# A change to a kernel

A Trainium2 kernel in raw Bass. Each change is traced through the code before it is run; then its result is given, and at the end why.

## The inputs

From the reference program:

~~~python
kernel_name = 'mk_seq_preln_d4_jaxref_r8_8fc7a2'
~~~

The reference program's inputs, by name, type and shape:

~~~text
L0_attn_x: float32 [4, 512, 128]
L0_attn_g1: float32 [128]
L0_attn_b1: float32 [128]
L0_attn_Wqkv_a: float32 [128, 384]
L0_attn_bqkv_a: float32 [384]
L0_attn_Wp_a: float32 [128, 128]
L0_attn_bp_a: float32 [128]
L0_attn_Wqkv_s: float32 [128, 384]
L0_attn_bqkv_s: float32 [384]
L0_attn_Wo_s: float32 [128, 128]
L0_attn_bo_s: float32 [128]
L0_attn_Wo: float32 [128, 128]
L0_attn_bo: float32 [128]
L0_attn_gm: float32 [128]
L0_attn_bm: float32 [128]
L0_attn_W1: float32 [128, 512]
L0_attn_b1m: float32 [512]
L0_attn_W2: float32 [512, 128]
L0_attn_b2m: float32 [128]
L0_ffn_gate_w: float32 [8, 128]
L0_ffn_experts_gate_up: float32 [8, 352, 128]
L0_ffn_experts_down: float32 [8, 128, 176]
L0_ffn_shared_gate_w: float32 [352, 128]
L0_ffn_shared_up_w: float32 [352, 128]
L0_ffn_shared_down_w: float32 [128, 352]
L0_ffn_shared_expert_gate_w: float32 [1, 128]
L1_attn_ln_g: float32 [128]
L1_attn_ln_b: float32 [128]
L1_attn_qkv_w: float32 [384, 128]
L1_attn_qkv_b: float32 [384]
L1_attn_gate_w: float32 [128, 128]
L1_attn_gate_b: float32 [128]
L1_attn_proj_w: float32 [128, 128]
L1_attn_proj_b: float32 [128]
L1_ffn_gate_w: float32 [16, 128]
L1_ffn_gate_bias: float32 [16]
L1_ffn_Wg: float32 [16, 64, 128]
L1_ffn_Wu: float32 [16, 64, 128]
L1_ffn_Wd: float32 [16, 128, 64]
L1_ffn_Ws_g: float32 [128, 128]
L1_ffn_Ws_u: float32 [128, 128]
L1_ffn_Ws_d: float32 [128, 128]
L2_attn_ln_w: float32 [128]
L2_attn_ln_b: float32 [128]
L2_attn_Wi: float32 [64, 128]
L2_attn_bi: float32 [64]
L2_attn_Wf: float32 [64, 128]
L2_attn_bf: float32 [64]
L2_attn_Wz: float32 [64, 128]
L2_attn_bz: float32 [64]
L2_attn_Wo: float32 [64, 128]
L2_attn_bo: float32 [64]
L2_attn_Wp: float32 [128, 64]
L2_attn_bp: float32 [128]
L2_ffn_W_fc: float32 [512, 128]
L2_ffn_W_proj: float32 [128, 512]
L3_attn_wq: float32 [128, 128]
L3_attn_bq: float32 [128]
L3_attn_wk: float32 [128, 128]
L3_attn_bk: float32 [128]
L3_attn_wv: float32 [128, 128]
L3_attn_bv: float32 [128]
L3_attn_wo: float32 [128, 128]
L3_attn_bo: float32 [128]
L3_ffn_router_w: float32 [128, 8]
L3_ffn_router_b: float32 [8]
L3_ffn_w1: float32 [8, 128, 512]
L3_ffn_b1: float32 [8, 512]
L3_ffn_gate: float32 [8, 512]
L3_ffn_w2: float32 [8, 512, 128]
L3_ffn_b2: float32 [8, 128]
L3_ffn_sw1: float32 [128, 256]
L3_ffn_sb1: float32 [256]
L3_ffn_sgate: float32 [256]
L3_ffn_sw2: float32 [256, 128]
L3_ffn_sb2: float32 [128]
L3_ffn_shared_weight: float32 []
L3_ffn_ln_g: float32 [128]
L3_ffn_ln_b: float32 [128]
~~~

## The kernel

This version passes the check below. Parts that the changes do not touch are left out, as marked.

~~~python
from contextlib import ExitStack
import numpy as np
import concourse.bass as bass
from concourse import mybir
F32 = mybir.dt.float32
BF16 = mybir.dt.bfloat16
ALU = mybir.AluOpType
ACT = mybir.ActivationFunctionType
AX = mybir.AxisListType
P = 128
B, L, D, H = 2, 512, 128, 16
E = D // H
NT = B * L // P
TPB = L // P
TOK = B * L
PASSES = 2
HALF = 512
VW = 32
PICK = 4 * E + 4
GROUPS = H // 4
SCALE = float(E) ** -0.5
NEG = -1e30
EPS = 1e-5
SPIKE_STEPS = 5
Q_PARTS = (0, 0, 1, 1, 0, 2)
K_PARTS = (0, 1, 0, 1, 2, 0)
STACK = 96
M_ROW = 96
MOE = {"L0": dict(blocks=14, experts=8, table=9, topk=2, glu=True),
# ... lines 30 to 168 left out
    n0 = MOE["L0"]["blocks"] * P
    gu = g["L0_ffn_experts_gate_up"]
    gate = padded(np.concatenate([gu[:, :176].reshape(-1, D), g["L0_ffn_shared_gate_w"]], 0).T, n0)
# ... lines 172 to 175 left out
    gate = np.concatenate([g["L1_ffn_Wg"].reshape(-1, D), g["L1_ffn_Ws_g"]], 0).T
# ... lines 177 to 199 left out
    last = (n - 1) // 4
# ... lines 201 to 205 left out
def program(nc, T, at, shapes, stop=99):
    with ExitStack() as ctx, ExitStack() as ctx_loop:
        def sb(name, shape, dt=F32):
            return ctx.enter_context(nc.sbuf_tensor(name, shape, dt))
        sems = {}
        def S(name):
            if name not in sems:
                sems[name] = phase["sems"].enter_context(nc.semaphore(name.replace(".", "_")))
            return sems[name]
        ONCE = {n: ctx.enter_context(nc.semaphore(n)) for n in
                ("rows_in", "cf_in", "cb_in", "ones_in", "wall_L0", "wall_L1", "wall_L2", "wall_L3",
                 "zero_in", "v_ready", "half_ready", "stack_zero", "q_zero")}
        PS = ctx.enter_context(nc.psum_tensor("PS", [P, 8, 512], F32))
        X = sb("X", [P, NT, D])
        A = sb("A", [P, NT, D])
        A2 = sb("A2", [P, NT, D])
        AT = sb("AT", [P, TOK])
        NTT = sb("NTT", [P, TOK])
        T0 = sb("T0", [P, TOK])
        T1 = sb("T1", [P, TOK])
        T2 = sb("T2", [P, TOK])
        T3 = sb("T3", [P, TOK])
        OT = sb("OT", [P, TOK])
        QS = sb("QS", [P, H, TOK], BF16)
        KS = sb("KS", [P, H, TOK], BF16)
        V = sb("V", [P, NT, H, VW])
        BIG = sb("BIG", [P, GROUPS, TOK])
        PR = sb("PR", [P, 8, 512])
# ... lines 234 to 243 left out
        GM = sb("GM", [P, NT])
# ... lines 245 to 247 left out
        small = sb("small", [P, 8, NT])
        MX = sb("MX", [P, 2, 16])
        MXR = sb("MXR", [P, 2, 16])
        MP = sb("MP", [P, 2, 4, 3, 4], BF16)
        MR = sb("MR", [48, 512], BF16)
        CW = sb("CW", [P, NT, 17])
        CWR = sb("CWR", [P, NT, 17])
        CP = sb("CP", [P, NT, 3, 17], BF16)
        b1g = sb("b1g", [P, 34, 2])
        GB = sb("GB", [P, PER_EXPERT, 2])
        CE = sb("CE", [P, NT])
        zero = sb("zero", [1, 512], BF16)
        vec = sb("vec", [P, 4])
        def parts_of(which, i):
            n = 3 * which + i
            return BIG[:, n // 2, :].bitcast(BF16)[:, (n % 2) * TOK:(n % 2 + 1) * TOK]
        def w(layer, name, a=0, b=None):
            o, n, r = at[layer][name]
            return WALL[layer][0:r, o + a:o + (n if b is None else b)]
        def cf(name, a=0, b=None):
            o, n, r = at["cf"][name]
            return CF[:, o + a:o + (n if b is None else b)]
        def cb(name):
            o, n, r = at["cb"][name]
            return CB[:, o:o + n]
# ... lines 273 to 277 left out
        def half(h):
            return slice(HALF * h, HALF * (h + 1))
        def tile(t):
            return slice(P * t, P * (t + 1))
        def bank(i, n=1):
            return PS[:, i, :] if n == 1 else PS[:, i:i + n, :].rearrange("p a b -> p (a b)")
        def tok(buf):
            return buf[:, :].rearrange("p (t d) -> p t d", t=NT)
        def flat(buf):
            return buf[:, :, :].rearrange("p t d -> p (t d)")
        with nc.Block() as once:
            @once.sync
            def _(sp):
# ... lines 291 to 300 left out
            def _(v):
                v.memset(QS[:, :, :].rearrange("p h t -> p (h t)").bitcast(F32), 0.0).then_inc(ONCE["q_zero"], 1)
            @once.gpsimd
            def _(g):
# ... lines 305 to 307 left out
                g.memset(V[:, :, :, :], 0.0).then_inc(ONCE["v_ready"], 1)
                g.wait_ge(ONCE["v_ready"], 1)
                g.memset(V[:, :, :, E], 1.0).then_inc(ONCE["v_ready"], 1)
        NORMS = {
# ... lines 312 to 315 left out
            "n1f": (X, False, [(A, AT, None)]),
            "n2": (X, True, [(A2, NTT, (w("L2", "ln_w"), w("L2", "ln_b")))]),
            "n2f": (X, False, [(A, AT, None)]),
# ... lines 319 to 325 stand in the diff
                if before:
                    before(hf)
                for t in range(TPB * hf, TPB * (hf + 1)):
                    v.bn_stats(stats[:, t, :], src[:, t, :]).then_inc(S("norm_stats"), 1)
                v.wait_ge(S("norm_stats"), NT * NORM_AT[k] + TPB * (hf + 1))
                for t in range(TPB * hf, TPB * (hf + 1)):
                    v.bn_aggr(moments[:, t, :], stats[:, t, :]).then_inc(S("norm_moments"), 1)
            def normed(dst, rstd, signal):
                for t in range(NT):
                    if t % TPB == 0:
                        v.wait_ge(S("norm_rstd"), 2 * NORM_AT[k] + t // TPB + 1)
                    v.tensor_scalar(dst[:, t, :], src[:, t, :], moments[:, t, 0:1], small[:, rstd, t:t + 1],
                                    ALU.subtract, ALU.mult).then_inc(S(k + signal), 1)
            if k == "n0":
                normed(A2, 5, "_second")
                normed(A, 1, "_first")
            else:
                if not second or len(turns) == 2:
# ... lines 344 to 355 stand in the diff
                    chain(g.tensor_scalar(small[:, 0, ts], var, EPS, None, ALU.add))
                if NORMS[k][1]:
                    chain(g.tensor_scalar(small[:, 4, ts], var, 1.0 + EPS, EPS * EPS, ALU.mult, ALU.add))
                if first:
                    last = g.tensor_tensor(small[:, 1, ts], small[:, 0, ts], small[:, 7, ts], ALU.pow)
                if NORMS[k][1]:
                    last = g.tensor_tensor(small[:, 5, ts], small[:, 4, ts], small[:, 7, ts], ALU.pow)
                last.then_inc(S("norm_rstd"), 1)
        def tensor_norm(pe, k):
            for s, (src, _, affine) in enumerate(NORMS[k][2]):
                for hf in range(2):
# ... lines 367 to 492 stand in the diff
        def score_1(pe, a, n):
            pl = plan(a)
            G, u = divmod(n, pl["units"])
# ... lines 496 to 498 left out
            if a == "a":
                first = G % TPB == 0
                pe.matmul(bank(b), cb("ident"), cb("mask_q0" if first else "mask_q"), start=True, stop=True, skip_group_check=True)
                for j in range(2):
                    h = 2 * u + j
                    lo = 1 if first else 0
                    last = pe.matmul(PS[:, b, 256 * j + 128 * lo:256 * (j + 1)], QS[0:STACK, h, tile(G)],
                                     KS[0:STACK, h, P * (G - 1 + lo):P * (G + 1)], start=False, stop=True,
                                     skip_group_check=True)
# ... lines 508 to 513 left out
        def max_1(v, a, n):
            pl = plan(a)
# ... lines 516 to 523 left out
        def max_parts(v, a, G, link):
            pl = plan(a)
# ... lines 526 to 528 left out
            m, left = MX[:, G % 2, :], MXR[:, G % 2, :]
# ... lines 530 to 532 left out
            else:
                m, left = (y.rearrange("p (t h) -> p t h", t=4) for y in (m, left))
# ... lines 535 to 549 left out
                    last = pe.transpose(out[0:12, tile(t)], mp[:, 12 * t:12 * (t + 1)], cb("ident"))
# ... lines 551 to 567 left out
        def score_2(pe, a, n):
            pl = plan(a)
# ... lines 570 to 590 left out
        def exp_2(act, a, n):
            pl = plan(a)
# ... lines 593 to 596 left out
        def values(pe, a, i):
            pl = plan(a)
# ... lines 599 to 614 left out
            else:
                bt, g = divmod(G, GROUPS)
                for j in range(4):
                    last = pe.matmul(PS[32 * j:32 * j + 32, 6, :], V[:, TPB * bt + k, 4 * g + j, :],
                                     PR[:, (i * per + j) % 8, :], start=(k == 0), stop=(k == 3),
                                     tile_position=(0, 32 * j))
            last.then_inc(S(a + ".pv"), 1)
# ... lines 622 to 627 stand in the diff
                bt, g = divmod(G, GROUPS)
                i = act.activation(BIG[:, g, half(bt)], bank(6), ACT.Copy)
            i.then_inc(S(a + ".out"), 1)
        def steps(a):
            pl = plan(a)
            n, u = 8 * pl["units"], pl["units"]
            for s in range(-pl["lead"], n):
                one = s + pl["lead"]
                turn = one // u - 1 if one % u == 2 and one >= u and one // u <= 8 else None
# ... lines 637 to 646 stand in the diff
                    turn_max(pe, a, turn)
                if s >= 0:
# ... lines 649 to 652 left out
        def scalar_softmax(act, a):
            pl = plan(a)
# ... lines 655 to 662 left out
        def vector_softmax(v, a, link):
            pl = plan(a)
            for n in range(8 * pl["units"]):
                max_1(v, a, n)
# ... lines 667 to 682 stand in the diff
                    h = 4 * g + j
                    last = pe.matmul(PS[:, i % 2, tile(j)], KS[0:STACK, h, tile(n)], QS[0:STACK, h, tile(n)],
# ... lines 685 to 710 left out
            for n in range(NT):
                if n % TPB < TPB - 1:
                    state(n)
                for g in range(GROUPS):
                    i = GROUPS * n + g + 1
                    if i < GROUPS * NT:
                        products(*divmod(i, GROUPS))
                    through(n, g)
        def vector_linear(v, a):
# ... lines 720 to 726 stand in the diff
                if n % TPB < TPB - 1:
                    v.wait_ge(S(a + ".state"), n - n // TPB + 1)
                    if n >= 1:
                        v.wait_ge(S(a + ".pv"), GROUPS * n)
                    v.tensor_tensor(SM[:, (n + 1) % 2, :], bank(4), cf("block"), ALU.mult
                                    ).then_inc(S(a + ".state_in"), 1)
                for g in range(GROUPS):
# ... lines 734 to 737 left out
                    v.tensor_tensor(PR[:, i % 4, :].rearrange("p (j q) -> p j q", j=4),
# ... lines 739 to 745 stand in the diff
                               ACT.Copy).then_inc(S(a + ".out"), 1)
        def tensor_gather(pe, a):
            pe.wait_ge(S(a + ".out"), 8)
            for hf in range(2):
                for t in range(TPB):
                    for g in range(GROUPS):
                        last = pe.matmul(PS[:, 2 * hf + t // 2, (t % 2) * 4 * PICK + g * PICK:
                                            (t % 2) * 4 * PICK + (g + 1) * PICK],
                                         BIG[:, g, tile(TPB * hf + t)], cf("pick"), start=True, stop=True,
                                         skip_group_check=True)
# ... lines 756 to 759 left out
                    last = pe.transpose(PS[:, 4 + hf, tile(t)], T3[:, tile(TPB * hf + t)], cf("ident"))
# ... lines 761 to 778 left out
        def scalar_gather(act, a):
            for hf in range(2):
                act.wait_ge(S(a + ".ot_turned"), hf + 1)
                act.activation(OT[:, half(hf)], bank(4 + hf), ACT.Copy).then_inc(S(a + ".ot"), 1)
        def tensor_back(pe, name, bias, lhs, rhs, depth=1, ready=None):
            for hf in range(2):
# ... lines 785 to 788 left out
                for t in range(TPB):
                    for k in range(depth):
                        last = pe.matmul(PS[:, 4 + hf, tile(t)], lhs(k, TPB * hf + t), rhs(k, TPB * hf + t),
# ... lines 792 to 803 stand in the diff
            gu, dn, t3 = T["in" + m], T["down" + m], 3 * c["table"]
# ... lines 805 to 827 left out
        def tensor_router(pe, m):
# ... lines 829 to 835 stand in the diff
        def tensor_experts(pe, m):
            c = MOE[m]
            units, t3, E1 = 2 * c["blocks"], 3 * c["table"], c["table"]
            tensor_router(pe, m)
            for hf in range(2):
                pe.matmul(bank(6 if hf == 0 else 5), zero[:, 0:P], zero[:, :], start=True, stop=True,
                          skip_group_check=True)
# ... lines 843 to 851 left out
            def front(n, q):
                s = (q // 2) % 2
                hf = q % 2
                if q % 2 == 0:
                    if isinstance(n, int):
                        pe.wait_ge(S(f"{m}.gu{s}"), 32 * (n // 4 + 1))
                    else:
                        i4, _ = n_parts[0]
# ... lines 860 to 911 left out
        def vector_experts(v, m, link):
            c = MOE[m]
            def unit(n, q):
# ... lines 915 to 918 left out
                src = PR[:, 2 + s, :]
# ... lines 920 to 959 left out
                    last = pe.transpose(PS[0:E1, 2 + hf, tile(t)], CW[:, TPB * hf + t, 0:E1], cf("ident"))
# ... lines 961 to 1016 left out
        def rank_of(v, link, s, n, k, before, out, scratch, scratch2):
            G = s.shape[1]
# ... lines 1019 to 1049 left out
        def vector_route(v, m, link):
# ... lines 1051 to 1070 left out
                link(v.tensor_tensor(sfc, sc, w("L1", "router1_b").unsqueeze(1).to_broadcast([P, NT, 16]), ALU.add))
# ... lines 1072 to 1121 left out
            n3 = 3 * E1
            cp = CPV(m).rearrange("p t (a e) -> p t a e", a=3)
            cw, left = CW[:, :, 0:E1], CWR[:, :, 0:E1]
# ... lines 1125 to 1139 left out
        def vector_add_experts(v, m, link, hf):
            v.wait_ge(S(m + ".down"), 2 * MOE[m]["blocks"] - 1 + hf)
            ts = slice(TPB * hf, TPB * (hf + 1))
# ... lines 1143 to 1153 left out
        def end_phase():
            phase["block"].close()
            numbers = sorted(x.num for x in sems.values())
            assert numbers == list(range(numbers[0], numbers[0] + len(numbers)))
# ... lines 1158 to 1163 stand in the diff
            sp.dma_start(flat(X), T["x"][bass.ds(pass_ * P, P), :]).then_inc(S("x_in"), 16)
            sync_stacks(sp, "a")
# ... lines 1166 to 1174 left out
        def _(g):
            chain = Link(g, S("gpsimd_chain"))
# ... lines 1177 to 1181 left out
        def _(act):
# ... lines 1183 to 1192 left out
            for m in range(4):
                for hf in range(2):
                    act.wait_ge(S("mlp.up"), 2 * m + hf + 1)
                    act.activation(BIG[:, m, half(hf)], bank((2 * m + hf) % 4), ACT.Gelu,
                                   bias=w("L0", "b1m", m, m + 1)).then_inc(S("mlp.gelu"), 1)
# ... lines 1198 to 1212 left out
        def _(v):
# ... lines 1214 to 1216 left out
            v.wait_ge(ONCE["cf_in"], 16)
# ... lines 1218 to 1222 left out
            link(v.tensor_scalar(flat(A2), bank(6, 2), w("L0", "bp_a"), None, ALU.add))
            vector_qk(v, "s", link)
            vector_linear(v, "s")
            vector_gather(v, "s", link)
# ... lines 1227 to 1236 stand in the diff
                v.wait_ge(ONCE["wall_L1"], 16)
                vector_norm(v, "n1", lambda hf: vector_add_experts(v, "L0", link, hf))
                vector_qk(v, "l", link)
# ... lines 1240 to 1246 stand in the diff
                    vector_add_experts(v, "L1", link, hf)
        @block.tensor
        def _(pe):
            pe.wait_ge(ONCE["cf_in"], 16)
            pe.wait_ge(ONCE["zero_in"], 1)
            tensor_norm(pe, "n0")
# ... lines 1253 to 1262 left out
            for hf in range(2):
                pe.wait_ge(S("s.ot"), hf + 1)
                pe.matmul(bank(6 + hf), w("L0", "Wo_s"), OT[:, half(hf)], start=True, stop=True
                          ).then_inc(S("s.proj"), 1)
# ... lines 1267 to 1273 stand in the diff
                    if n >= 4:
                        pe.wait_ge(S("mlp.gelu"), n - 3)
                    pe.matmul(bank(n % 4), w("L0", "W1", P * m, P * (m + 1)), T2[:, half(hf)],
                              start=True, stop=True).then_inc(S("mlp.up"), 1)
            pe.wait_ge(S("mlp.gelu"), 8)
# ... lines 1279 to 1281 left out
                tensor_norm(pe, "n0f")
                tensor_experts(pe, "L0")
            if stop > 2:
                tensor_norm(pe, "n1")
# ... lines 1286 to 1291 left out
                tensor_norm(pe, "n1f")
                tensor_experts(pe, "L1")
# ... lines 1294 to 1296 left out
        def _(sp):
# ... lines 1298 to 1302 left out
            for hf in range(2):
                sp.wait_ge(S("x_final"), hf + 1)
                sp.dma_start(T["out"][bass.ds(pass_ * P, P), half(hf)], flat(X)[:, half(hf)]
                             ).then_inc(S("out_done"), 16)
            sp.wait_ge(S("out_done"), 32)
# ... lines 1308 to 1331 stand in the diff
                    g.wait_ge(S("y_moments"), TPB * (hf + 1))
                    chain(g.tensor_scalar(small[:, 0, ts], moments[:, ts, 1], EPS, None, ALU.add))
# ... lines 1334 to 1336 left out
        def _(act):
            link = Link(act, S("scalar_chain"))
            if stop > 4:
                act.wait_ge(ONCE["wall_L2"], 16)
# ... lines 1341 to 1345 left out
                act.activation(T2[:, :], T2[:, :], ACT.Exp).then_inc(S("g.exp"), 1)
                act.wait_ge(S("g.c"), 1)
                act.activation(T3[:, half(1)], T3[:, half(0)], ACT.Tanh).then_inc(S("g.tanh"), 1)
            if stop > 5:
                scalar_norm(act, "n2f")
                for m in range(4):
                    for hf in range(2):
                        n = 2 * m + hf
                        act.wait_ge(S("spk.up"), n + 1)
# ... lines 1355 to 1360 stand in the diff
                scalar_qk(act, "f")
                scalar_softmax(act, "f")
# ... lines 1363 to 1368 left out
        def _(v):
# ... lines 1370 to 1373 left out
            if stop > 4:
# ... lines 1375 to 1386 left out
                v.tensor_tensor(T2[:, half(1)], lf, ms[:, 1:513], ALU.subtract).then_inc(S("g.arg"), 1)
# ... lines 1388 to 1390 left out
                v.tensor_tensor_scan(T3[:, half(0)], T2[:, half(1)], T2[:, half(0)], 0.0, ALU.mult, ALU.add
                                     ).then_inc(S("g.c"), 1)
# ... lines 1393 to 1399 stand in the diff
                                           in1=PR[:, n % 4, :], op0=ALU.max, op1=ALU.mult
                                           ).then_inc(S("spk.h"), 1)
                def spikes(hf):
                    v.wait_ge(S("spk.back"), hf + 1)
                    y, u = bank(4 + hf), T3[:, half(hf)]
                    m = [T0[:, half(hf)], T1[:, half(hf)]]
                    v.tensor_scalar(m[0], y, -1.0, None, ALU.mult).then_inc(S("spk.step"), 1)
                    v.wait_ge(S("spk.step"), SPIKE_STEPS * hf + 1)
                    for step in range(1, SPIKE_STEPS):
                        old, new = m[(step - 1) % 2], m[step % 2]
# ... lines 1410 to 1423 stand in the diff
            if stop > 6:
                v.wait_ge(ONCE["wall_L3"], 16)
                vector_norm(v, "n3", spikes)
                vector_qk(v, "f", link)
# ... lines 1428 to 1434 stand in the diff
                vector_experts_3(v, link)
                y = tok(T0)
                for hf in range(2):
                    v.wait_ge(S("L3.mixed"), 2 * L3_EXPERTS + hf + 1)
# ... lines 1439 to 1443 left out
                for hf in range(2):
                    v.wait_ge(S("y_rstd"), hf + 1)
                    for t in range(TPB * hf, TPB * (hf + 1)):
                        v.tensor_scalar(y[:, t, :], y[:, t, :], moments[:, t, 0:1], small[:, 1, t:t + 1],
                                        ALU.subtract, ALU.mult).then_inc(S("y_normed"), 1)
                    v.wait_ge(S("y_normed"), TPB * (hf + 1))
                    ts = slice(TPB * hf, TPB * (hf + 1))
                    scale = w("L3", "ln_g3").unsqueeze(1).to_broadcast([P, TPB, D])
                    link(v.tensor_tensor(y[:, ts, :], y[:, ts, :], scale, ALU.mult))
                    v.tensor_tensor(X[:, ts, :], X[:, ts, :], y[:, ts, :], ALU.add).then_inc(S("x_final"), 1)
            else:
                v.memset(vec[:, 3:4], 0.0).then_inc(S("x_final"), 2)
        @block.tensor
# ... lines 1457 to 1463 stand in the diff
                                         start=True, stop=True, tile_position=(0, 64 * b))
                    last.then_inc(S("g.proj"), 1)
                pe.wait_ge(S("g.h"), 1)
                tensor_back(pe, "g.back", "bp", lambda k, t: OT[64 * (t // TPB):64 * (t // TPB) + 64, tile(t % TPB)],
# ... lines 1468 to 1474 stand in the diff
                        pe.wait_ge(S("spk.h"), n - 3)
                    pe.matmul(bank(n % 4), w("L2", "W_fc", P * m, P * (m + 1)), AT[:, half(hf)],
                              start=True, stop=True).then_inc(S("spk.up"), 1)
# ... lines 1478 to 1483 stand in the diff
                tensor_softmax(pe, "f")
                tensor_gather(pe, "f")
# ... lines 1486 to 1488 left out
                tensor_norm(pe, "n3f")
                tensor_experts_3(pe)
        end_phase()
class Link:
    def __init__(self, eng, sem):
        self.eng, self.sem, self.n = eng, sem, 0
# ... lines 1495 to 1499 left out
def kernel(**inputs):
# ... lines 1501 to 1504 left out
    T = {n: nc.dram_tensor("in_" + n, a.shape, mybir.dt.from_np(a.dtype), kind="ExternalInput").ap()
         for n, a in arrays.items()}
    T = {n: ap.bitcast(BF16) if arrays[n].dtype == np.uint16 else ap for n, ap in T.items()}
    T["out"] = nc.dram_tensor("out", (PASSES * P, NT * D), F32, kind="ExternalOutput").ap()
# ... lines 1509 to 1512 left out
~~~

## The check

Each version is built for the chip and then run in the instruction-level simulator with its race detector on. The run must end, and the outputs must be finite and agree with the reference within bounds. A version can fail by a data race, a semaphore race, a deadlock, NaN or inf, wrong values, a read of memory that it has not written, or a refusal by the build. The simulator fills memory that was never written with NaN and refuses most reads of bytes that still belong to an earlier tile. The race detector takes semaphore waits and drains, with what follows from them, as order. Queue order serves between TensorE's matmuls and transposes, except in the row-tile case below; on another engine it does not order a compute instruction's write after an earlier compute instruction's read, whatever the distance. It also counts as data races, when nothing orders them, two engines on one PSUM bank and 32-partition quadrant, reads included; two matmuls from different row tiles of one tiling mode into one bank and quadrant; and two Pool instructions in which different Q7 cores both read or both write the same 16 partitions, the cores being counted from each operand's start partition. A wait on an engine's compute instruction covers its earlier compute instructions. Most reads of SBUF or PSUM bytes last written under another tensor's name are refused, padding included.

## Change 1, to the kernel above

~~~diff
--- before.py
+++ after.py
@@ -319,7 +319,12 @@
             "n3": (X, False, [(A, NTT, None)]),
             "n3f": (X, False, [(A, AT, None)]),
         }
-        NORM_AT = {k: i if i < 5 else i - 5 for i, k in enumerate(NORMS)}
+        PHASE_1 = ("n0", "n0m", "n0f", "n1", "n1f")
+        NORM_AT = {k: i if i < len(PHASE_1) else i - len(PHASE_1) for i, k in enumerate(NORMS)}
+        TURNED_AT = {k: 2 * sum(len(NORMS[j][2]) for j in NORMS if NORM_AT[j] < NORM_AT[k] and
+                                (j in PHASE_1) == (k in PHASE_1)) for k in NORMS}
+        def wait_norm(eng, k, n):
+            eng.wait_ge(S("norm_in"), TURNED_AT[k] + n)
         def vector_norm(v, k, before=None):
             src, second, turns = NORMS[k]
             for hf in range(2):
@@ -344,12 +349,10 @@
                     normed(tok(T1) if k == "n0m" else A, 1, "_first")
                 if second:
                     normed(A2, 5, "_second")
-        def gpsimd_norm(g, k, chain, before=None):
+        def gpsimd_norm(g, k, chain):
             first = not NORMS[k][1] or k != "n2"
             for hf in range(2):
                 ts = slice(TPB * hf, TPB * (hf + 1))
-                if before:
-                    before(hf)
                 g.wait_ge(S("norm_moments"), NT * NORM_AT[k] + TPB * (hf + 1))
                 var = moments[:, ts, 1]
                 if first:
@@ -367,126 +370,161 @@
                     pe.wait_ge(S(k + ("_second" if src is A2 else "_first")), TPB * (hf + 1))
                     for t in range(TPB):
                         last = pe.transpose(PS[:, 2 * s + hf, tile(t)], src[:, TPB * hf + t, :], cf("ident"))
-                    last.then_inc(S(k + "_turned"), 1)
+                    last.then_inc(S("norm_turned"), 1)
         def scalar_norm(act, k):
             for s, (_, dst, affine) in enumerate(NORMS[k][2]):
                 for hf in range(2):
-                    act.wait_ge(S(k + "_turned"), 2 * s + hf + 1)
+                    act.wait_ge(S("norm_turned"), TURNED_AT[k] + 2 * s + hf + 1)
                     if affine is None:
                         i = act.activation(dst[:, half(hf)], bank(2 * s + hf), ACT.Copy)
                     else:
                         i = act.activation(dst[:, half(hf)], bank(2 * s + hf), ACT.Identity,
                                            bias=affine[1], scale=affine[0])
-                    i.then_inc(S(k + "_in"), 1)
+                    i.then_inc(S("norm_in"), 1)
         LAYER = {"a": "L0", "s": "L0", "l": "L1", "f": "L3"}
         FROM = {"a": "n0", "s": "n0", "l": "n1", "f": "n3"}
         LINEAR = {"s": (SCALE, 1.0, 1e-4, 1e-6), "l": (None, None, 0.0, 1e-5)}
         def tensor_qkv(pe, a):
             lay = LAYER[a]
-            pe.wait_ge(S(FROM[a] + "_in"), 4 if a == "l" else 2)
             pe.wait_ge(ONCE["wall_" + lay], 16)
             if a == "a":
                 pe.wait_ge(ONCE["rows_in"], 16)
             if a == "s":
                 pe.wait_ge(S("a.ot"), 2)
-            for i, m in enumerate(("_wq", "_wk")):
+            if a == "l":
                 for hf in range(2):
+                    wait_norm(pe, "n1", hf + 1)
+                    pe.matmul(bank(4 + hf), w(lay, "gate_w"), AT[:, half(hf)], start=True, stop=True
+                              ).then_inc(S("l.gate"), 1)
+            def heads(hf):
+                wait_norm(pe, FROM[a], hf + (3 if a == "l" else 1))
+                for i, m in enumerate(("_wq", "_wk")):
                     pe.matmul(bank(2 * i + hf), w(lay, a + m), NTT[:, half(hf)], start=True, stop=True
                               ).then_inc(S(a + ".qk"), 1)
-            if a == "l":
-                for hf in range(2):
-                    pe.matmul(bank(4 + hf), w(lay, "gate_w"), AT[:, half(hf)], start=True, stop=True
-                              ).then_inc(S("l.gate"), 1)
-                pe.wait_ge(S("l.gate_sig"), 1)
-                for t in range(NT):
-                    last = pe.matmul(PS[:, 6, t:t + 1], T2[:, tile(t)], cf("ones"), start=(t == 0), stop=True,
-                                     skip_group_check=True)
+            def gate_mean(hf):
+                pe.wait_ge(S("l.gate_sig"), hf + 1)
+                for t in range(TPB):
+                    last = pe.matmul(PS[:, 6 + hf, t:t + 1], T2[:, tile(TPB * hf + t)], cf("ones"),
+                                     start=(t == 0), stop=True, skip_group_check=True)
                 last.then_inc(S("l.gate_mean"), 1)
-                pe.wait_ge(S("l.gate_inverse"), 1)
-                for hf in range(2):
-                    for t in range(TPB):
-                        last = pe.transpose(PS[:, 6 + hf, tile(t)], GM[:, TPB * hf + t:TPB * hf + t + 1]
-                                            .to_broadcast([P, P]), cf("ident"))
-                    last.then_inc(S("l.gate_row"), 1)
-            for hf in range(2):
+            def gate_row(hf):
+                pe.wait_ge(S("l.gate_inverse"), hf + 1)
+                for t in range(TPB):
+                    last = pe.transpose(PS[:, 6 + hf, tile(t)], GM[:, TPB * hf + t:TPB * hf + t + 1]
+                                        .to_broadcast([P, P]), cf("ident"))
+                last.then_inc(S("l.gate_row"), 1)
+            def values_of(hf):
                 pe.matmul(bank(4 + hf), row("ones"), row4(a + "_bv"), start=True, stop=True, skip_group_check=True)
                 for t in range(TPB):
                     last = pe.matmul(PS[:, 4 + hf, tile(t)], NTT[:, tile(TPB * hf + t)], w(lay, a + "_wv"),
                                      start=False, stop=True, skip_group_check=True)
                 last.then_inc(S(a + ".v"), 1)
-        def vector_v(v, a):
-            for hf in range(2):
-                v.wait_ge(S(a + ".v"), hf + 1)
-                if a == "a":
-                    v.wait_ge(ONCE["v_ready"], 2)
-                v.tensor_copy(V[:, TPB * hf:TPB * (hf + 1), :, 0:E],
-                              bank(4 + hf).rearrange("p (t h e) -> p t h e", t=TPB, h=H)
-                              ).then_inc(S(a + ".v_in"), 1)
+            if a == "l":
+                heads(0)
+                gate_mean(0)
+                heads(1)
+                gate_mean(1)
+                gate_row(0)
+                values_of(0)
+                gate_row(1)
+                values_of(1)
+            else:
+                for hf in range(2):
+                    heads(hf)
+                    values_of(hf)
+        def vector_v(v, a, hf):
+            v.wait_ge(S(a + ".v"), hf + 1)
+            if a == "a":
+                v.wait_ge(ONCE["v_ready"], 2)
+            v.tensor_copy(V[:, TPB * hf:TPB * (hf + 1), :, 0:E],
+                          bank(4 + hf).rearrange("p (t h e) -> p t h e", t=TPB, h=H)
+                          ).then_inc(S(a + ".v_in"), 1)
         def scalar_qk(act, a):
             lay = LAYER[a]
-            if a in "af":
-                for i, (dst, bias) in enumerate(((T0, "_bq"), (T1, "_bk"))):
-                    act.wait_ge(S(a + ".qk"), 2 * i + 2)
-                    act.activation(dst[:, :], bank(2 * i, 2), ACT.Identity, bias=w(lay, a + bias)
-                                   ).then_inc(S(a + ".f"), 1)
-            else:
-                if a == "l":
-                    act.wait_ge(S("l.gate"), 2)
-                    act.activation(T2[:, :], bank(4, 2), ACT.Sigmoid, bias=w("L1", "gate_b")
+            if a == "l":
+                for hf in range(2):
+                    act.wait_ge(S("l.gate"), hf + 1)
+                    act.activation(T2[:, half(hf)], bank(4 + hf), ACT.Sigmoid, bias=w("L1", "gate_b")
                                    ).then_inc(S("l.gate_sig"), 1)
+            for hf in range(2):
                 for i, dst in enumerate((T0, T1)):
-                    act.wait_ge(S(a + ".z"), i + 1)
-                    act.activation((T2 if i == 0 else T3)[:, :], dst[:, :], ACT.Exp).then_inc(S(a + ".e"), 1)
-            for i, dst in enumerate((T0, T1)):
-                act.wait_ge(S(a + ".f"), i + 1)
-                act.activation(parts_of(i, 0), dst[:, :], ACT.Copy).then_inc(S(a + ".p0"), 1)
-            for i in range(2):
-                act.wait_ge(S(a + ".r"), i + 1)
-                act.activation(parts_of(i, 1), (T2, T3)[i][:, :], ACT.Copy).then_inc(S(a + ".p1"), 1)
+                    n, dst, e, src = 2 * hf + i, dst[:, half(hf)], (T2, T3)[i][:, half(hf)], bank(2 * i + hf)
+                    bias = w(lay, a + ("_bq", "_bk")[i])
+                    if a == "l":
+                        act.wait_ge(S("l.z"), n + 1)
+                        act.activation(e, dst, ACT.Exp).then_inc(S("l.e"), 1)
+                        act.wait_ge(S("l.e"), n + 1)
+                        act.activation(dst, dst, ACT.Relu).then_inc(S("l.relu"), 1)
+                    elif a == "s":
+                        act.wait_ge(S("s.qk"), n + 1)
+                        if i == 0:
+                            act.wait_ge(S("s.bias"), 1)
+                            bias = vec[:, 2:3]
+                        act.activation(e, src, ACT.Exp, bias=bias, scale=SCALE if i == 0 else 1.0
+                                       ).then_inc(S("s.e"), 1)
+                        act.activation(dst, src, ACT.Relu, bias=bias, scale=SCALE if i == 0 else 1.0
+                                       ).then_inc(S("s.relu"), 1)
+                    else:
+                        act.wait_ge(S(a + ".qk"), n + 1)
+                        act.activation(dst, src, ACT.Identity, bias=bias).then_inc(S(a + ".f"), 1)
+                        act.activation(parts_of(i, 0)[:, half(hf)], src, ACT.Identity, bias=bias
+                                       ).then_inc(S(a + ".p0"), 1)
+                if a in LINEAR:
+                    for i, dst in enumerate((T0, T1)):
+                        act.wait_ge(S(a + ".f"), 2 * hf + i + 1)
+                        act.activation(parts_of(i, 0)[:, half(hf)], dst[:, half(hf)], ACT.Copy
+                                       ).then_inc(S(a + ".p0"), 1)
+                for i in range(2):
+                    act.wait_ge(S(a + ".r"), 2 * hf + i + 1)
+                    act.activation(parts_of(i, 1)[:, half(hf)], (T2, T3)[i][:, half(hf)], ACT.Copy
+                                   ).then_inc(S(a + ".p1"), 1)
         def vector_qk(v, a, link):
             lay = LAYER[a]
-            if a in LINEAR:
-                sq, sk, plus, _ = LINEAR[a]
+            if a == "s":
+                v.tensor_scalar(vec[:, 2:3], w("L0", "s_bq"), SCALE, None, ALU.mult).then_inc(S("s.bias"), 1)
+            for hf in range(2):
+                hs, ts = half(hf), slice(TPB * hf, TPB * (hf + 1))
                 if a == "l":
-                    v.wait_ge(S("l.gate_mean"), 1)
-                    link(v.tensor_scalar(GM[:, :], PS[:, 6, 0:NT], EPS, None, ALU.add))
-                    v.reciprocal(GM[:, :], GM[:, :]).then_inc(S("l.gate_inverse"), 1)
-                    v.wait_ge(S("l.gate_row"), 2)
-                    link(v.tensor_tensor(T3[:, :], bank(6, 2), T2[:, :], ALU.mult))
-                for i, (dst, bias, s) in enumerate(((T0, "_bq", sq), (T1, "_bk", sk))):
-                    v.wait_ge(S(a + ".qk"), 2 * i + 2)
-                    if a == "l":
-                        z = v.scalar_tensor_tensor(out=dst[:, :], in0=bank(2 * i, 2), scalar=w(lay, a + bias),
-                                                   in1=T3[:, :], op0=ALU.add, op1=ALU.mult)
-                    else:
-                        z = v.tensor_scalar(dst[:, :], bank(2 * i, 2), w(lay, a + bias), s, ALU.add, ALU.mult)
-                    z.then_inc(S(a + ".z"), 1)
-                for i, dst in enumerate((T0, T1)):
-                    e = (T2, T3)[i]
-                    v.wait_ge(S(a + ".e"), i + 1)
-                    link(v.tensor_scalar(e[:, :], e[:, :], 1.0, plus, ALU.min, ALU.add))
-                    v.scalar_tensor_tensor(out=dst[:, :], in0=dst[:, :], scalar=0.0, in1=e[:, :],
-                                           op0=ALU.max, op1=ALU.add).then_inc(S(a + ".f"), 1)
-                v.wait_ge(S(a + ".f"), 2)
-            for i, (src, left) in enumerate(((T0, T2), (T1, T3))):
-                v.wait_ge(S(a + ".p0"), i + 1)
-                v.tensor_tensor(left[:, :], src[:, :], parts_of(i, 0), ALU.subtract).then_inc(S(a + ".r"), 1)
-            vector_v(v, a)
-            for i, left in enumerate((T2, T3)):
-                v.wait_ge(S(a + ".p1"), i + 1)
-                v.tensor_tensor(parts_of(i, 2), left[:, :], parts_of(i, 1), ALU.subtract
-                                ).then_inc(S(a + ".p2"), 1)
+                    v.wait_ge(S("l.gate_mean"), hf + 1)
+                    link(v.tensor_scalar(GM[:, ts], PS[:, 6 + hf, 0:TPB], EPS, None, ALU.add))
+                    v.reciprocal(GM[:, ts], GM[:, ts]).then_inc(S("l.gate_inverse"), 1)
+                    v.wait_ge(S("l.gate_row"), hf + 1)
+                    link(v.tensor_tensor(T3[:, hs], bank(6 + hf), T2[:, hs], ALU.mult))
+                    for i, (dst, bias) in enumerate(((T0, "_bq"), (T1, "_bk"))):
+                        v.wait_ge(S("l.qk"), 2 * hf + i + 1)
+                        v.scalar_tensor_tensor(out=dst[:, hs], in0=bank(2 * i + hf), scalar=w(lay, a + bias),
+                                               in1=T3[:, hs], op0=ALU.add, op1=ALU.mult).then_inc(S("l.z"), 1)
+                if a in LINEAR:
+                    for i, dst in enumerate((T0, T1)):
+                        e = (T2, T3)[i][:, hs]
+                        if a == "s":
+                            v.wait_ge(S("s.e"), 2 * hf + i + 1)
+                            link(v.tensor_scalar(e, e, 1.0, LINEAR[a][2], ALU.min, ALU.add))
+                        v.wait_ge(S(a + ".relu"), 2 * hf + i + 1)
+                        v.scalar_tensor_tensor(out=dst[:, hs], in0=e, scalar=1.0 + LINEAR[a][2], in1=dst[:, hs],
+                                               op0=ALU.min, op1=ALU.add).then_inc(S(a + ".f"), 1)
+                    v.wait_ge(S(a + ".f"), 2 * hf + 2)
+                for i, (src, left) in enumerate(((T0, T2), (T1, T3))):
+                    v.wait_ge(S(a + ".p0"), 2 * hf + i + 1)
+                    v.tensor_tensor(left[:, hs], src[:, hs], parts_of(i, 0)[:, hs], ALU.subtract
+                                    ).then_inc(S(a + ".r"), 1)
+                vector_v(v, a, hf)
+                for i, left in enumerate((T2, T3)):
+                    v.wait_ge(S(a + ".p1"), 2 * hf + i + 1)
+                    v.tensor_tensor(parts_of(i, 2)[:, hs], left[:, hs], parts_of(i, 1)[:, hs], ALU.subtract
+                                    ).then_inc(S(a + ".p2"), 1)
+        STACK_DMAS = 16 * (len(Q_PARTS) + len(K_PARTS))
         def sync_stacks(sp, a):
             sp.wait_ge(ONCE["stack_zero"], 1)
             sp.wait_ge(ONCE["q_zero"], 1)
-            for part in range(3):
-                for i, (dst, groups) in enumerate(((QS, Q_PARTS), (KS, K_PARTS))):
-                    sp.wait_ge(S(a + f".p{part}"), i + 1)
-                    for g, p in enumerate(groups):
-                        if p == part:
-                            sp.dma_start(dst[E * g:E * (g + 1), :, :], parts_of(i, part)
-                                         ).then_inc(S(a + ".stacked"), 16)
-        STACK_DMAS = 16 * (len(Q_PARTS) + len(K_PARTS))
+            for hf in range(2):
+                for part in range(3):
+                    for i, (dst, groups) in enumerate(((QS, Q_PARTS), (KS, K_PARTS))):
+                        sp.wait_ge(S(a + f".p{part}"), 2 * hf + i + 1)
+                        for g, p in enumerate(groups):
+                            if p == part:
+                                sp.dma_start(dst[E * g:E * (g + 1), :, half(hf)], parts_of(i, part)[:, half(hf)]
+                                             ).then_inc(S(a + f".stacked{hf}"), 16)
         def plan(a):
             u = 8 if a == "a" else 16
             return dict(units=u, per=2 if a == "a" else 4, lead=u + u // 2)
@@ -622,6 +660,9 @@
         def copy_out(act, a, G):
             pl = plan(a)
             act.wait_ge(S(a + ".pv"), (G + 1) * (pl["units"] // pl["per"]))
+            if G == 0:
+                act.wait_ge(S(a + ".stacked0"), STACK_DMAS)
+                act.wait_ge(S(a + ".stacked1"), STACK_DMAS)
             if a == "a":
                 i = act.activation(BIG[:, :, tile(G)], bank(6).rearrange("p (g q) -> p g q", g=GROUPS), ACT.Copy)
             else:
@@ -637,10 +678,13 @@
                 yield s, (one if one < n else None), turn
         def tensor_softmax(pe, a):
             pl = plan(a)
-            pe.wait_ge(S(a + ".stacked"), STACK_DMAS)
+            pe.wait_ge(S(a + ".p0"), 4)
+            pe.wait_ge(S(a + ".stacked0"), STACK_DMAS)
             pe.wait_ge(ONCE["ones_in"], 16)
             pe.wait_ge(ONCE["cb_in"], 16)
             for s, one, turn in steps(a):
+                if one == 4 * pl["units"]:
+                    pe.wait_ge(S(a + ".stacked1"), STACK_DMAS)
                 if one is not None:
                     score_1(pe, a, one)
                 if turn is not None:
@@ -667,16 +711,18 @@
                 if n % pl["units"] == pl["units"] - 1:
                     max_parts(v, a, n // pl["units"], link)
         def tensor_linear(pe, a):
-            pe.wait_ge(S(a + ".f"), 2)
             pe.wait_ge(S(a + ".v_in"), 2)
             for hf in range(2):
+                pe.wait_ge(S(a + ".f"), 2 * hf + 2)
                 for t in range(TPB):
                     last = pe.transpose(PS[:, 4 + hf, tile(t)], T1[:, tile(TPB * hf + t)], cf("ident"))
                 last.then_inc(S(a + ".k_turned"), 1)
             pe.wait_ge(S(a + ".k_in"), 2)
-            pe.wait_ge(S(a + ".stacked"), STACK_DMAS)
+            pe.wait_ge(S(a + ".stacked0"), STACK_DMAS)
             def products(n, g):
                 i = GROUPS * n + g
+                if i == GROUPS * TPB:
+                    pe.wait_ge(S(a + ".stacked1"), STACK_DMAS)
                 if i >= 2:
                     pe.wait_ge(S(a + ".masked"), i - 1)
                 for j in range(4):
@@ -720,7 +766,7 @@
             for hf in range(2):
                 v.wait_ge(S(a + ".k_turned"), hf + 1)
                 if hf == 0:
-                    v.wait_ge(S(a + ".p2"), 2)
+                    v.wait_ge(S(a + ".p2"), 4)
                 v.tensor_copy(T2[:, half(hf)], bank(4 + hf)).then_inc(S(a + ".k_in"), 1)
             mask = cf("causal").unsqueeze(1).to_broadcast([P, 4, P])
             for n in range(NT):
@@ -739,7 +785,8 @@
                                     bank(i % 2).rearrange("p (j q) -> p j q", j=4), mask, ALU.mult
                                     ).then_inc(S(a + ".masked"), 1)
         def scalar_linear(act, a):
-            act.wait_ge(S(a + ".stacked"), STACK_DMAS)
+            act.wait_ge(S(a + ".stacked0"), STACK_DMAS)
+            act.wait_ge(S(a + ".stacked1"), STACK_DMAS)
             for n in range(NT):
                 act.wait_ge(S(a + ".pv"), GROUPS * (n + 1))
                 act.activation(BIG[:, :, tile(n)], bank(2 + n % 2).rearrange("p (g q) -> p g q", g=GROUPS),
@@ -792,12 +839,11 @@
                                          start=(not bias and t == 0 and k == 0), stop=True,
                                          skip_group_check=True)
                 last.then_inc(S(name), 1)
-        def vector_back(v, name, dst, other, done, hf):
+        def vector_back(v, name, dst, other, link, hf):
             v.wait_ge(S(name), hf + 1)
             ts = slice(TPB * hf, TPB * (hf + 1))
-            v.tensor_tensor(dst[:, ts, :], bank(4 + hf).rearrange("p (t d) -> p t d", t=TPB),
-                            other[:, ts, :], ALU.add).then_inc(S(done), 1)
-            v.wait_ge(S(done), hf + 1)
+            link(v.tensor_tensor(dst[:, ts, :], bank(4 + hf).rearrange("p (t d) -> p t d", t=TPB),
+                                 other[:, ts, :], ALU.add))
         FFN = {"L0": "n0f", "L1": "n1f", "L3": "n3f"}
         def sync_experts(sp, m):
             c = MOE[m]
@@ -829,7 +875,7 @@
             NR = {"L0": 9, "L1": 16, "L3": 8}[m]
             for t in range(NT):
                 if t % TPB == 0:
-                    pe.wait_ge(S(FFN[m] + "_in"), t // TPB + 1)
+                    wait_norm(pe, FFN[m], t // TPB + 1)
                 last = pe.matmul(PS[:, 7, 32 * t:32 * t + NR], AT[:, tile(t)], w(m, "router" + m[1]),
                                  start=(t == 0), stop=True, skip_group_check=True)
             last.then_inc(S(m + ".logits"), 1)
@@ -1158,6 +1204,8 @@
             nc.all_engine_barrier(sems_to_clear=range(numbers[0], numbers[-1] + 1))
             phase["sems"].close()
             sems.clear()
+        def SPIKES(n):
+            return PR[:, 6 + n % 2, :].bitcast(BF16)[:, HALF * (n // 2 % 2):HALF * (n // 2 % 2 + 1)]
         block = begin_phase()
         @block.sync
         def _(sp):
@@ -1227,10 +1275,10 @@
             v.wait_ge(S("s.proj"), 2)
             v.scalar_tensor_tensor(out=flat(A2), in0=bank(6, 2), scalar=w("L0", "bo_s"), in1=flat(A2),
                                    op0=ALU.add, op1=ALU.add).then_inc(S("s.sum"), 1)
-            vector_norm(v, "n0m", lambda hf: vector_back(v, "mixed", tok(T0), A, "x1", hf))
+            vector_norm(v, "n0m", lambda hf: vector_back(v, "mixed", tok(T0), A, link, hf))
             link(v.tensor_tensor(flat(X), flat(X), T0[:, :], ALU.add))
             if stop > 1:
-                vector_norm(v, "n0f", lambda hf: vector_back(v, "mlp.back", X, X, "mlp.done", hf))
+                vector_norm(v, "n0f", lambda hf: vector_back(v, "mlp.back", X, X, link, hf))
                 vector_route(v, "L0", link)
                 vector_experts(v, "L0", link)
             if stop > 2:
@@ -1240,7 +1288,7 @@
                 vector_linear(v, "l")
                 vector_gather(v, "l", link)
             if stop > 3:
-                vector_norm(v, "n1f", lambda hf: vector_back(v, "l.back", X, X, "l.done", hf))
+                vector_norm(v, "n1f", lambda hf: vector_back(v, "l.back", X, X, link, hf))
                 vector_route(v, "L1", link)
                 vector_experts(v, "L1", link)
                 for hf in range(2):
@@ -1267,7 +1315,7 @@
             pe.wait_ge(S("s.sum"), 1)
             tensor_back(pe, "mixed", "bo", lambda k, t: flat(A2)[:, tile(t)], lambda k, t: w("L0", "Wo"))
             tensor_norm(pe, "n0m")
-            pe.wait_ge(S("n0m_in"), 2)
+            wait_norm(pe, "n0m", 2)
             for m in range(4):
                 for hf in range(2):
                     n = 2 * m + hf
@@ -1308,24 +1356,9 @@
         @block.gpsimd
         def _(g):
             chain = Link(g, S("gpsimd_chain"))
-            def count(hf):
-                spiked = OT[:, half(hf)]
-                for step in range(SPIKE_STEPS):
-                    m, n = (T0, T1)[step % 2][:, half(hf)], T2[:, half(hf)]
-                    g.wait_ge(S("spk.step"), SPIKE_STEPS * hf + step + 1)
-                    if step == 0:
-                        i = g.tensor_scalar(n, m, -1.0, None, ALU.is_lt)
-                    else:
-                        g.wait_ge(S("spk.counted"), SPIKE_STEPS * hf + step)
-                        chain(g.tensor_scalar(spiked, m, -1.0, None, ALU.is_lt))
-                        i = g.tensor_tensor(n, n, spiked, ALU.add)
-                    i.then_inc(S("spk.counted"), 1)
             for i, k in enumerate(("n2", "n2f", "n3", "n3f")):
                 if stop > i + 4:
-                    gpsimd_norm(g, k, chain, count if k == "n3" else None)
-            if stop == 6:
-                count(0)
-                count(1)
+                    gpsimd_norm(g, k, chain)
             if stop > 7:
                 for hf in range(2):
                     ts = slice(TPB * hf, TPB * (hf + 1))
@@ -1355,6 +1388,21 @@
                         if n >= 4:
                             act.wait_ge(S("spk.h"), n - 3)
                         act.activation(PR[:, n % 4, :], bank(n % 4), ACT.Relu).then_inc(S("spk.relu"), 1)
+                def spiked(hf):
+                    for step in range(SPIKE_STEPS):
+                        n = SPIKE_STEPS * hf + step
+                        sign = PR[:, 4 + n % 2, :]
+                        act.wait_ge(S("spk.step"), n + 1)
+                        if n >= 2:
+                            act.wait_ge(S("spk.spiked"), n - 1)
+                        act.activation(sign, (T0, T1)[step % 2][:, half(hf)], ACT.Sign, scale=-0.5,
+                                       bias=small[:, 7, 0:1]).then_inc(S("spk.sign"), 1)
+                        act.wait_ge(S("spk.sign"), n + 1)
+                        if n >= 4:
+                            act.wait_ge(S("spk.counted"), n - 3)
+                        act.activation(SPIKES(n), sign, ACT.Relu).then_inc(S("spk.spiked"), 1)
+                spiked(0)
+                spiked(1)
             if stop > 6:
                 act.wait_ge(ONCE["wall_L3"], 16)
                 scalar_norm(act, "n3")
@@ -1393,7 +1441,7 @@
                 v.wait_ge(S("g.tanh"), 1)
                 v.tensor_tensor(OT[:, half(0)], T1[:, half(1)], T3[:, half(1)], ALU.mult).then_inc(S("g.h"), 1)
             if stop > 5:
-                vector_norm(v, "n2f", lambda hf: vector_back(v, "g.back", X, X, "g.done", hf))
+                vector_norm(v, "n2f", lambda hf: vector_back(v, "g.back", X, X, link, hf))
                 for n in range(8):
                     v.wait_ge(S("spk.relu"), n + 1)
                     v.scalar_tensor_tensor(out=BIG[:, n // 2, half(n % 2)], in0=bank(n % 4), scalar=0.0,
@@ -1410,14 +1458,15 @@
                         link(v.scalar_tensor_tensor(out=u, in0=old, scalar=0.9, in1=y,
                                                     op0=ALU.mult, op1=ALU.subtract))
                         if step >= 2:
-                            v.wait_ge(S("spk.counted"), SPIKE_STEPS * hf + step - 1)
+                            v.wait_ge(S("spk.sign"), SPIKE_STEPS * hf + step - 1)
                         v.scalar_tensor_tensor(out=new, in0=old, scalar=-1.0, in1=u,
                                                op0=ALU.is_lt, op1=ALU.add).then_inc(S("spk.step"), 1)
                         v.wait_ge(S("spk.step"), SPIKE_STEPS * hf + step + 1)
                     v.wait_ge(S("spk.counted"), SPIKE_STEPS * (hf + 1))
                     ts = slice(TPB * hf, TPB * (hf + 1))
-                    link(v.scalar_tensor_tensor(out=X[:, ts, :], in0=tok(T2)[:, ts, :], scalar=1.0 / SPIKE_STEPS,
-                                                in1=X[:, ts, :], op0=ALU.mult, op1=ALU.add))
+                    link(v.scalar_tensor_tensor(out=X[:, ts, :], in0=bank(6 + hf).rearrange("p (t d) -> p t d", t=TPB),
+                                                scalar=1.0 / SPIKE_STEPS, in1=X[:, ts, :],
+                                                op0=ALU.mult, op1=ALU.add))
                 if stop == 6:
                     spikes(0)
                     spikes(1)
@@ -1428,7 +1477,7 @@
                 vector_softmax(v, "f", link)
                 vector_gather(v, "f", link)
             if stop > 7:
-                vector_norm(v, "n3f", lambda hf: vector_back(v, "f.back", X, X, "f.done", hf))
+                vector_norm(v, "n3f", lambda hf: vector_back(v, "f.back", X, X, link, hf))
                 vector_route(v, "L3", link)
                 shift = w("L3", "ln_b3").unsqueeze(1).to_broadcast([P, NT, D])
                 link(v.tensor_tensor(X[:, :, :], X[:, :, :], shift, ALU.add))
@@ -1457,7 +1506,7 @@
         def _(pe):
             if stop > 4:
                 tensor_norm(pe, "n2")
-                pe.wait_ge(S("n2_in"), 2)
+                wait_norm(pe, "n2", 2)
                 for i, m in enumerate(("Wi", "Wf", "Wz", "Wo")):
                     for b in range(B):
                         last = pe.matmul(PS[64 * b:64 * b + 64, i, :], w("L2", m), NTT[:, half(b)],
@@ -1468,7 +1517,7 @@
                             lambda k, t: w("L2", "Wp")[64 * (t // TPB):64 * (t // TPB) + 64, :])
             if stop > 5:
                 tensor_norm(pe, "n2f")
-                pe.wait_ge(S("n2f_in"), 2)
+                wait_norm(pe, "n2f", 2)
                 for n in range(8):
                     m, hf = divmod(n, 2)
                     if n >= 4:
@@ -1478,6 +1527,14 @@
                 pe.wait_ge(S("spk.h"), 8)
                 tensor_back(pe, "spk.back", None, lambda k, t: BIG[:, k, tile(t)],
                             lambda k, t: w("L2", "W_proj", P * k, P * (k + 1)), depth=4)
+                def counted(hf):
+                    for step in range(SPIKE_STEPS):
+                        n = SPIKE_STEPS * hf + step
+                        pe.wait_ge(S("spk.spiked"), n + 1)
+                        pe.matmul(bank(6 + hf), cb("ident"), SPIKES(n), start=(step == 0), stop=True,
+                                  skip_group_check=True).then_inc(S("spk.counted"), 1)
+                counted(0)
+                counted(1)
             if stop > 6:
                 tensor_norm(pe, "n3")
                 tensor_qkv(pe, "f")
~~~

### Trace

1. The hunks in order.
 - Norm table: adds `PHASE_1`, `TURNED_AT`, `wait_norm`; one pair `norm_turned`/`norm_in` replaces the per-norm names.
 - `gpsimd_norm`: loses `before`.
 - `tensor_qkv`, `vector_v`, `scalar_qk`, `vector_qk`: go by half over T0-T3, BIG parts, GM, banks 0-7. For "s" the Q bias, times SCALE, sits in `vec[:, 2:3]`.
 - `sync_stacks`: half-width DMAs, semaphores `stacked0` and `stacked1`.
 - `copy_out`, `tensor_softmax`, `tensor_linear`, `vector_linear`, `scalar_linear`: new waits.
 - `vector_back`: uses `link`.
 - Spike count: moves from Pool to ScalarE (PR 4-7) and TensorE (banks 6, 7).
 - The remaining hunks pass `link` or call `wait_norm`.

2. Shared norm counts. `TURNED_AT[k]` is twice the number of turns of earlier norms in the phase. TensorE alone increments `norm_turned`, ScalarE alone `norm_in`, both in norm order. For the phase-two norms, each with one turn, the bases are 0, 2, 4, 6. n3 waits for 5 and 6, and `wait_norm(pe, "n2f", 2)` waits for 4, which is n2f's second half. Can another increment meet a wait? Each semaphore has one incrementing engine, so no.

3. Does "l" read the right turn? `wait_norm(pe, "n1", hf + 1)` precedes a read of AT, and `heads` waits for hf + 3 before NTT. That needs AT as n1's first turn; that entry is left out. Two turns agree with the old wait of 4. Banks: turn 0 is evacuated from 0 and 1, turn 1 from 2 and 3. `heads(0)` at count 3 writes banks 0 and 2, both read; `heads(1)` at 4 writes 1 and 3.

4. The gate writes bank 4 at norm count 1 and bank 5 at 2. Experts keep an accumulator in bank 5, which VectorE reads in `vector_add_experts(1)`. `vector_norm` runs `before` for both halves ahead of any `normed`, so even count 1 follows that read. ScalarE's earlier PSUM reads precede its own `norm_in` instruction.

5. "l" chain, half 0. `gate_mean(0)` waits for `l.gate_sig` 1 and writes bank 6, columns 0-3. VectorE reads them, and `reciprocal` signals `l.gate_inverse` 1. `gate_row(0)` overwrites bank 6 only then. `gate_mean(1)` meanwhile is in bank 7. `values_of(0)` writes bank 4 after `gate_mean(1)` has waited for `l.gate_sig` 2, so both sigmoid reads are over. `gate_row(1)` waits for inverse 2; VectorE reaches it after `vector_v(0)` (needs `l.v` 1, issued before) and p2 (needs ScalarE p1 of half 0). No cycle.

6. Overwrites in "l". `Exp` of i=0 writes T2's half after `l.z` 1, which follows VectorE's `T3 = bank * T2` and TensorE's gate mean. `Exp` of i=1 overwrites T3 after `l.z` 2, the last read of T3. The in-place `Relu` waits for `l.e` n+1. VectorE waits for `l.relu` before `min(e, 1.0) + dst`: with plus 0 this equals the old expression.

7. "s". `heads` signals bank 0, bank 2, bank 1, bank 3; ScalarE's index `2 * hf + i` reads `bank(2 * i + hf)` in the same order. Exp and Relu use SCALE times x plus SCALE times bias for Q and scale 1 for K, as before. The result min(min(e,1)+1e-4, 1.0001)+relu is unchanged. `vec[:, 2:3]` is written before `s.bias` 1. T0 and T1 are now first written by ScalarE rather than VectorE: can gather "a" still be reading? TensorE waits for `a.ot` 2, which follows T3's transposes and so VectorE's earlier work. VectorE's remaining A2 sum reads banks 6 and 7, untouched.

8. "a" and "f". ScalarE gives `.f` and `.p0` from PSUM; VectorE waits for p0, which covers the earlier `.f` write. p0, r, p1, p2 each count 1, 2 in half 0 and 3, 4 in half 1, matching `2 * hf + i + 1`. The half-0 loop needs `a.v` 1, and TensorE issues `heads(0), values_of(0)` first. It closes.

9. Stacks. Six DMAs for Q and six for K per half give 192 on each semaphore, and every reader waits for 192, so no partial count is trusted. Destination `[8, 16, 512]` has as many elements as source `[128, 512]`. Consumers: "a" has G = 4 as the first tile of half 1, "f" has G = 4 as batch 1's first group, and `one == 4 * units` waits there. K of tile G-1 for G<4 lies in half 0. In the linear attentions `i == 16` is n = 4. BIG is overwritten only after both semaphores, in `copy_out` at G 0 and in `scalar_linear`.

10. `tensor_softmax` now starts before half 1 has finished on VectorE. `p0` 4 covers ScalarE's reads of banks 0-3. Could `score_1` enter bank 5 while `vector_v(1)` reads it? Its bank choice is left out. `max_1` comes after `vector_qk` on VectorE, so any bank reached only after a maximum is safe. The explicit p0 wait suits first scores in banks 0-3, but the point stays open. V's reads in `values` follow exponentials that need the maxima, and so `vector_v(1)`.

11. Linear. TensorE waits for `v_in` 2 before banks 4 and 5, and `f` 2 then 4 for T1's halves. T2 is overwritten after p2 4, hence after all left-over reads. Products enter banks 0 and 1 after `k_in` 2, which follows p2 4 and so all qk evacuations.

12. Spikes, values. `Sign(-0.5*m + small[:, 7])`: small 7 is the exponent of the inverse square root, which must be -0.5, giving +1 exactly for m < -1, 0 at -1. Relu gives 1 or 0, exact in bf16. The identity matmul with `start=(step == 0)` sums five terms exactly in fp32. This replaces the Pool count.

13. Spikes, slots. Sign uses PR 4 and 5; n=2 waits for spiked 1, so Relu 0 has read slot 4. `SPIKES(0..3)` are PR 6 low, 7 low, 6 high, 7 high; n=4 waits for counted 1, n=9 for 6. VectorE's `new` at step 2 of half 0 waits for `spk.sign` 1, the read of that T0 half. At step 4 of half 1 it waits for 8, index 7, which read step 2. Relu waits for Sign on its own engine, needed there.

14. Spike banks and progress. VectorE reads bank 6 after counted 5, bank 7 after 10; TensorE's second half is in bank 7 during the first read. Only one STT input is PSUM. VectorE, ScalarE and TensorE take half 0 then half 1, so no cycle; Pool only waits for moments. T0 and T1 are reused in "f" after n3's `normed`, which follows both `spikes` calls. The exponentials over PR follow TensorE scores, later than the counting matmuls. `cb_in` was awaited in phase one.

15. `vector_back` drops `x1`, `mlp.done` and the like. The printed waits on them were inside that function; `link` orders X or T0 for `bn_stats`, as it does for the other dependent vector operations. No remaining printed line waits for the removed names.

16. Weighing. No printed path gives a fault. The riskiest new access is TensorE's early `score_1` beside VectorE's read of bank 5; the p0 wait covers banks 0-3, with the bank formula unseen. Next is n1's turn order, also unseen. Were either wrong, a race would be first. The forecast is a pass.

Verdict before the run: it passes the check (chance of passing: 83 in 100).

### Result

The version passed the check.

## Why change 1 passed

A near version deadlocked:

~~~text
DeadlockException: Deadlock detected!
simulate(): machine quiescent with 66 timeline(s) still parked — deadlock:
  core 0 I-4353: parked on SemWait { wait: SyncWait { sync_type: semaphore, id: 247, ant_name: Some("f_p0"), wait_mode: sem_ge_imm, wait_value: Some(1), wait_reg: None }, receive_overhead_ns: 0 }
  core 0 I-4477: parked on SemWait { wait: SyncWait { sync_type: semaphore, id: 239, ant_name: Some("norm_moments"), wait_mode: sem_ge_imm, wait_value: Some(20), wait_reg: None }, receive_overhead_ns: 35 }
[cut]
~~~

From that version to this one:

~~~diff
--- before.py
+++ after.py
@@ -1389,17 +1389,17 @@
                             act.wait_ge(S("spk.h"), n - 3)
                         act.activation(PR[:, n % 4, :], bank(n % 4), ACT.Relu).then_inc(S("spk.relu"), 1)
-            def spiked(hf):
-                for step in range(SPIKE_STEPS):
-                    n = SPIKE_STEPS * hf + step
-                    sign = PR[:, 4 + n % 2, :]
-                    act.wait_ge(S("spk.step"), n + 1)
-                    if n >= 2:
-                        act.wait_ge(S("spk.spiked"), n - 1)
-                    act.activation(sign, (T0, T1)[step % 2][:, half(hf)], ACT.Sign, scale=-0.5,
-                                   bias=small[:, 7, 0:1]).then_inc(S("spk.sign"), 1)
-                    act.wait_ge(S("spk.sign"), n + 1)
-                    if n >= 4:
-                        act.wait_ge(S("spk.counted"), n - 3)
-                    act.activation(SPIKES(n), sign, ACT.Relu).then_inc(S("spk.spiked"), 1)
+                def spiked(hf):
+                    for step in range(SPIKE_STEPS):
+                        n = SPIKE_STEPS * hf + step
+                        sign = PR[:, 4 + n % 2, :]
+                        act.wait_ge(S("spk.step"), n + 1)
+                        if n >= 2:
+                            act.wait_ge(S("spk.spiked"), n - 1)
+                        act.activation(sign, (T0, T1)[step % 2][:, half(hf)], ACT.Sign, scale=-0.5,
+                                       bias=small[:, 7, 0:1]).then_inc(S("spk.sign"), 1)
+                        act.wait_ge(S("spk.sign"), n + 1)
+                        if n >= 4:
+                            act.wait_ge(S("spk.counted"), n - 3)
+                        act.activation(SPIKES(n), sign, ACT.Relu).then_inc(S("spk.spiked"), 1)
                 spiked(0)
                 spiked(1)
~~~

The version could most easily have broken at the ScalarE producer of the spike count, because VectorE and TensorE both wait on it. VectorE stops at `v.wait_ge(S("spk.sign"), SPIKE_STEPS * hf + step - 1)`, first for 1 at step 2. TensorE's `counted` stops at `pe.wait_ge(S("spk.spiked"), n + 1)`. Here `def spiked(hf):` stands inside `if stop > 5:`, and `spiked(0)` and `spiked(1)`, level with the `def`, are calls that issue the ten Sign and ten Relu instructions.

In the near version the `def` stood one level further left, so the two call lines fell into the function's own body. Nothing outside ever called it, and ScalarE went on to `scalar_norm(act, "n3")` with no spike instruction issued.

The message fits. VectorE runs `spikes(0)` as `before` of n3, so it never reaches n3's `bn_aggr`. The wait for `norm_moments` 20 is 8 * 2 + 4, n3's first half, likely Pool in `gpsimd_norm`. The `f_p0` wait for 1 is likely `sync_stacks(sp, "f")`, further downstream. The printed lines of the message do not show the `spk.sign` and `spk.spiked` waits themselves. The rule, that a wait needs an issued increment, comes from the code; Python's indentation decides it.

The trace in hindsight. The forecast was right. Steps 13 and 14 carried it: recounted, the slots, the waits of 1 and 8 on `spk.sign`, 1 and 6 on `spk.counted`, and the reads after 5 and 10 hold. Step 14 closed progress by the common half order without checking that `spiked(0)` and `spiked(1)` are calls outside the function, the point on which the near version failed. Steps 3, 10 and 12 rested on left-out lines: n1's turn order, the bank of `score_1`, and the value in `small[:, 7, 0:1]`. For the simulator's run the pass settles these three; for a chip it settles nothing, not run.

To carry over. When work moves to another engine through a nested helper, check by indentation that the helper is called at that engine's level, so that every new wait has an issued increment.
